# A change to a kernel

A Trainium2 kernel in raw Bass. Each change is traced through the code before it is run; then its result is given, and at the end why.

## The inputs

The reference program's inputs, by name, type and shape:

~~~text
r_dense_x: float32 [1024, 13]
r_discrete_x: int32 [1024, 26]
L0_rec_lin_emb: float32 [26, 100000, 1]
L0_rec_emb_W: float32 [26, 100000, 16]
L0_rec_dense_W: float32 [13, 1]
L0_rec_dense_b: float32 [1]
L0_rec_W1: float32 [429, 1024]
L0_rec_b1: float32 [1024]
L0_rec_bn1_g: float32 [1024]
L0_rec_bn1_b: float32 [1024]
L0_rec_W2: float32 [1024, 512]
L0_rec_b2: float32 [512]
L0_rec_bn2_g: float32 [512]
L0_rec_bn2_b: float32 [512]
L0_rec_W3: float32 [512, 256]
L0_rec_b3: float32 [256]
L0_rec_bn3_g: float32 [256]
L0_rec_bn3_b: float32 [256]
L0_rec_Wout: float32 [256, 1]
L0_rec_bout: float32 [1]
L0_rec_dense_proj: float32 [13, 16]
L0_rec_cin_W0: float32 [128, 39, 39]
L0_rec_cin_W1: float32 [128, 128, 39]
L0_rec_cin_W2: float32 [128, 128, 39]
L0_rec_cin_out_W: float32 [384, 1]
L0_rec_cin_out_b: float32 [1]
~~~

## The kernel

This version passes the check below.

~~~python
import concourse.bass as bass
from concourse import mybir
from contextlib import ExitStack
import math
P = 128
B = 1024
NS = 26
ND = 13
N = NS + ND
D = 16
V = 100000
F = 128
NT = B // P
NPAIR = NT // 2
DG = 4
NG = D // DG
CW = DG * P
NCH = 2 * NG
ROT = 21
RPT = 3
KT = ROT // RPT
KR = RPT * N
KQ = 2 * N
SLOT = N + 1
XR = 2 * SLOT + 1
EW = SLOT * D
DIN = NS * D + ND
H1, H2, H3 = 1024, 512, 256
K0, K1, K2, K3 = 4, H1 // P, H2 // P, H3 // P
KLAST = DIN - (K0 - 1) * P
PW = 2 * P
ROWS = [K1, K1, K1, K2, K2, K2, K3, K3, K3, K3]
AT = [sum(ROWS[:i]) for i in range(len(ROWS) + 1)]
NPRM = AT[-1]
WO = AT[9]
RSQ = 1.0 / math.sqrt(1.0 + 1e-5)
RING = 8
NW = 96
PLAN = {(c, 2): ("xt", c + 2) for c in range(NCH)} | {(c, 5): ("x3", c + 2) for c in range(NCH)}
PLAN |= {(c, 3): ("dn", (c + 2) // NG) for c in (NG - 2, 2 * NG - 2)}
PLAN |= {(3, 0): ("out", 1, 0), (3, 3): ("out", 1, 1), (3, 4): ("out", 1, 2), (3, 6): ("out", 1, 3),
         (4, 0): ("out", 1, 4), (4, 3): ("out", 1, 5), (4, 4): ("out", 1, 6), (4, 6): ("out", 1, 7),
         (5, 6): ("out", 2, 0), (6, 0): ("out", 2, 1), (6, 4): ("out", 2, 2), (6, 6): ("out", 2, 3),
         (7, 4): ("out", 3, 0), (7, 6): ("out", 3, 1)}
SPLITS = {(4, 2): (1, 0, K1 // 2), (5, 1): (1, K1 // 2, K1 // 2), (7, 1): (2, 0, K2)}
SW = N + ROT - 2
TB = 11
SELW = (KT + 1) * KR
def build(nc, dense_x, discrete_x, lin_emb, emb_W, dense_W, dense_b, W1, b1, g1, be1, W2, b2, g2, be2,
          W3, b3, g3, be3, Wout, bout, dense_proj, cin_W0, cin_W1, cin_W2, cin_out_W, cin_out_b,
          consts, out):
    fp32 = mybir.dt.float32
    fr = mybir.dt.float32r
    i32 = mybir.dt.int32
    ALU = mybir.AluOpType
    ACT = mybir.ActivationFunctionType
    AX = mybir.AxisListType
    emb_rows = emb_W.rearrange("f v d -> (f v) d")
    lin_rows = lin_emb.rearrange("f v d -> (f v) d")
    with ExitStack() as ctx:
        def sb(name, shape, dt=fp32):
            return ctx.enter_context(nc.sbuf_tensor(name, shape, dt))
        def pb(name, shape, dt=fp32):
            return ctx.enter_context(nc.psum_tensor(name, shape, dt))
        def sem(name):
            return ctx.enter_context(nc.semaphore(name))
        ident = sb("ident", [P, P])
        identr = sb("identr", [P, P], fr)
        sel = sb("sel", [XR, KT + 1, KR], fr)
        ones = sb("ones", [P, 1])
        cinw = sb("cinw", [P, 3])
        prm = sb("prm", [P, NPRM])
        scale = sb("scale", [P, K1 + K2 + K3])
        shift = sb("shift", [P, K1 + K2 + K3])
        scalars = sb("scalars", [P, 3])
        bias = sb("bias", [P, 1])
        proj = sb("proj", [P, ND, D])
        dW = sb("dW", [P, ND])
        Vx = sb("Vx", [P, NW])
        AH = sb("AH", [KR, KT, P], fr)
        AL = sb("AL", [KR, KT, P], fr)
        BH = sb("BH", [KR, KT, P], fr)
        BL = sb("BL", [KR, KT, P], fr)
        W1H = sb("W1H", [P, K0, H1], fr)
        W2H = sb("W2H", [P, K1, H2], fr)
        W3H = sb("W3H", [P, K2, H3], fr)
        with ExitStack() as early:
            d1raw, d2raw, d3raw = [early.enter_context(nc.sbuf_tensor(name, shape, fp32)) for name, shape in (
                ("d1raw", [P, K0, H1]), ("d2raw", [P, K1, H2]), ("d3raw", [P, K2, H3]))]
        W1L = sb("W1L", [P, K0, H1], fr)
        W2L = sb("W2L", [P, K1, H2], fr)
        W3L = sb("W3L", [P, K2, H3], fr)
        A0H = sb("A0H", [P, K0, PW], fr)
        A0L = sb("A0L", [P, K0, PW], fr)
        idx = sb("idx", [P, NT, NS], i32)
        idx_emb = sb("idx_emb", [P, 2, NS], i32)
        idx_lin = sb("idx_lin", [P, 2, NS], i32)
        dns = sb("dns", [P, NT, ND])
        L = sb("L", [P, 2, NS])
        lin = sb("lin", [P, NPAIR, 2, NS])
        dlin = sb("dlin", [P, NT, ND])
        E = [sb(f"E{p}", [P, EW]) for p in range(2)]
        EE = [sb(f"EE{p}", [P, D, XR], fr) for p in range(2)]
        XT = [sb(f"XT{p}", [XR, CW], fr) for p in range(2)]
        X3 = [sb(f"X3{p}", [KR, CW]) for p in range(2)]
        Q = [sb(f"Q{s}", [KR, CW]) for s in range(4)]
        A0 = sb("A0", [P, K0, P])
        lsum = sb("lsum", [P, NT])
        dsum = sb("dsum", [P, NT])
        base = sb("base", [P, NT])
        res = sb("res", [P, NT])
        with ExitStack() as early:
            def eb(name, shape, dt=fp32):
                return early.enter_context(nc.sbuf_tensor(name, shape, dt))
            cst = eb("cst", [XR, SELW])
            prm_rows = eb("prm_rows", [NPRM, P])
            byrow = eb("byrow", [P, N * (SW + 1)])
            bycol = eb("bycol", [P, N * (SW + 1)])
            rotw = eb("rotw", [P, ROT, N])
            w0raw = eb("w0raw", [P, N * N])
            w2col = eb("w2col", [P, NW])
        QH = [sb(f"QH{s}", [KR, CW], fr) for s in range(RING)]
        QL = [sb(f"QL{s}", [KR, CW], fr) for s in range(RING)]
        with ExitStack() as early:
            raw = eb("raw", [P, 2 * F * N])
        w2raw, w1raw = raw[:, 0:F * N], raw[:, F * N:2 * F * N]
        x1 = sb("x1", [P, CW])
        A1 = sb("A1", [P, K1, PW])
        A1H = sb("A1H", [P, K1, PW], fr)
        A1L = sb("A1L", [P, K1, PW], fr)
        A2, A2H, A2L = A1[:, 0:K2, :], A1H[:, 0:K2, :], A1L[:, 0:K2, :]
        A3 = sb("A3", [P, K3, NPAIR, PW])
        red = sb("red", [P, NT, P])
        redc = sb("redc", [P, P])
        psS = [pb(f"psS{s}", [P, 512]) for s in range(2)]
        psR = [pb(f"psR{s}", [P, 512]) for s in range(2)]
        psA = [pb(f"psA{s}", [P, 512]) for s in range(2)]
        psB = [pb(f"psB{s}", [P, 512]) for s in range(2)]
        idx_in = sem("idx_in")
        w2_in = sem("w2_in")
        w1_in = sem("w1_in")
        w0_in = sem("w0_in")
        cinw_in = sem("cinw_in")
        prm_in = sem("prm_in")
        id_in = sem("id_in")
        cst_in = sem("cst_in")
        small_in = sem("small_in")
        d1_in = sem("d1_in")
        d2_in = sem("d2_in")
        d3_in = sem("d3_in")
        emb_in = [sem(f"emb_in{p}") for p in range(2)]
        lin_in = sem("lin_in")
        out_st = sem("out_st")
        pool_step = sem("pool_step")
        pool_go = sem("pool_go")
        lin_done = sem("lin_done")
        ones_set = sem("ones_set")
        prm_ps = sem("prm_ps")
        prm_sb = sem("prm_sb")
        aff = sem("aff")
        aff_done = sem("aff_done")
        w2_col = sem("w2_col")
        v_ps = sem("v_ps")
        v_sb = sem("v_sb")
        t_ps = sem("t_ps")
        sq_done = sem("sq_done")
        rotw_done = sem("rotw_done")
        rt_ps = sem("rt_ps")
        rt_hi = sem("rt_hi")
        rt_lo = sem("rt_lo")
        sel_done = sem("sel_done")
        wh_done = sem("wh_done")
        wl_done = sem("wl_done")
        prod_done = sem("prod_done")
        hi_done = sem("hi_done")
        lo_done = sem("lo_done")
        st_full = sem("st_full")
        st_free = sem("st_free")
        rot_full = sem("rot_full")
        mul_done = sem("mul_done")
        qh_done = sem("qh_done")
        ql_done = sem("ql_done")
        acc_done = sem("acc_done")
        x1_done = sem("x1_done")
        xy_done = sem("xy_done")
        red_done = sem("red_done")
        tot_done = sem("tot_done")
        in_h = sem("in_h")
        in_l = sem("in_l")
        act_h = sem("act_h")
        act_l = sem("act_l")
        fin_ps = sem("fin_ps")
        fin_sb = sem("fin_sb")
        block = ctx.enter_context(nc.Block())
        jobs = [("xt", 0), ("dn", 0), ("x3", 0), ("xt", 1), ("x3", 1)]
        before = len(jobs)
        jobs += [PLAN[c, k] for c in range(NCH) for k in range(KT) if (c, k) in PLAN]
        job = {name: n for n, name in enumerate(jobs)}
        STP = len(jobs) - before
        last_jobs = [x for x in jobs if x[0] == "out" or x[1] < (NCH if x[0] != "dn" else 2)]
        last_job = {name: n for n, name in enumerate(last_jobs)}
        assert STP % 2 == 0
        assert all(job[kind, n + m] - STP <= job[kind, n]
                   for kind, n, m in (("xt", 0, NCH), ("xt", 1, NCH), ("x3", 0, NCH), ("x3", 1, NCH), ("dn", 0, 2)))
        def number(i, name):
            return (last_job if isinstance(i, int) and i == NPAIR - 1 else job)[name]
        def emptied(i, *name):
            return STP * i + number(i, name) + 1
        @block.sync
        def _(sp):
            sp.dma_start(idx[:, :, :], discrete_x.rearrange("(p t) f -> p t f", t=NT)).then_inc(idx_in, 16)
            sp.dma_start(w2raw, cin_W2.rearrange("g f m -> g (f m)")).then_inc(w2_in, 16)
            sp.dma_start(w0raw[:, :], cin_W0.rearrange("f m n -> f (m n)")).then_inc(w0_in, 16)
            sp.dma_start(ident[:, :], consts[:, SELW:SELW + P]).then_inc(id_in, 16)
            sp.dma_start(w1raw, cin_W1.rearrange("f c n -> f (c n)")).then_inc(w1_in, 16)
            sp.dma_start(cst[:, :], consts[0:XR, 0:SELW]).then_inc(cst_in, 16)
            sp.dma_start(dns[:, :, :], dense_x.rearrange("(p t) f -> p t f", t=NT)).then_inc(small_in, 16)
            sp.dma_start(proj[:, :, :].rearrange("p j d -> p (j d)"),
                         dense_proj.rearrange("j d -> (j d)").partition_broadcast(P)).then_inc(small_in, 16)
            sp.dma_start(d1raw[:, 0:K0 - 1, :],
                         W1[0:(K0 - 1) * P, :].rearrange("(k p) n -> p k n", p=P)).then_inc(d1_in, 16)
            sp.dma_start(d1raw[0:KLAST, K0 - 1, :], W1[(K0 - 1) * P:DIN, :]).then_inc(d1_in, 16)
            sp.dma_start(d2raw[:, :, :], W2.rearrange("(k p) n -> p k n", p=P)).then_inc(d2_in, 16)
            sp.dma_start(d3raw[:, :, :], W3.rearrange("(k p) n -> p k n", p=P)).then_inc(d3_in, 16)
            sp.dma_start(dW[:, :], dense_W.rearrange("j o -> (j o)").partition_broadcast(P)).then_inc(small_in, 16)
            for j, src in enumerate((dense_b, bout, cin_out_b)):
                sp.dma_start(scalars[:, j:j + 1], src.partition_broadcast(P)).then_inc(small_in, 16)
            sp.wait_ge(fin_sb, 1)
            sp.dma_start(out.rearrange("(p t) o -> p (t o)", t=NT), res[:, :]).then_inc(out_st, 16)
            sp.wait_ge(out_st, 16)
        @block.gpsimd
        def _(pool):
            def gather(dst, idx_col, rows, f, done):
                pool.indirect_dma_start(dst, None, rows, bass.IndirectOffsetOnAxis(ap=idx_col, axis=0),
                                        element_offset=f * V * rows.shape[1]).then_inc(done, 16)
            def gather_lin(dst):
                for p in range(2):
                    for f in range(NS):
                        gather(dst[:, p, f:f + 1], idx_lin[:, p, f:f + 1], lin_rows, f, lin_in)
            def gather_emb_next(i, copied):
                for p in range(2):
                    pool.wait_ge(emb_in[p], 16 * NS * i + 16 * NS)
                nc.gpsimd.tensor_copy(idx_emb[:, :, :], idx[:, bass.ds(2 * i + 2, 2), :]).then_inc(pool_step, 1)
                pool.wait_ge(pool_step, copied)
                for p in range(2):
                    pool.wait_ge(lo_done, 2 * i + p + 1)
                    pool.wait_ge(st_free, emptied(i, "dn", p))
                    pool.sem_inc(pool_go, 1)
                    for f in range(NS):
                        gather(E[p][:, f * D:(f + 1) * D], idx_emb[:, p, f:f + 1], emb_rows, f, emb_in[p])
            pool.wait_ge(idx_in, 16)
            nc.gpsimd.tensor_copy(idx_emb[:, :, :], idx[:, 0:2, :]).then_inc(pool_step, 1)
            nc.gpsimd.tensor_copy(idx_lin[:, :, :], idx[:, 0:2, :]).then_inc(pool_step, 1)
            pool.wait_ge(pool_step, 2)
            for p in range(2):
                for f in range(NS):
                    gather(E[p][:, f * D:(f + 1) * D], idx_emb[:, p, f:f + 1], emb_rows, f, emb_in[p])
            sub = nc.gpsimd.tensor_tensor
            pool.wait_ge(wh_done, 1)
            sub(W1L[:, 0:K0 - 1, :], d1raw[:, 0:K0 - 1, :], W1H[:, 0:K0 - 1, :].bitcast(fp32),
                ALU.subtract)
            sub(W1L[0:KLAST, K0 - 1, :], d1raw[0:KLAST, K0 - 1, :],
                W1H[0:KLAST, K0 - 1, :].bitcast(fp32), ALU.subtract).then_inc(wl_done, 1)
            pool.wait_ge(wh_done, 2)
            sub(W2L[:, :, :], d2raw[:, :, :], W2H[:, :, :].bitcast(fp32), ALU.subtract).then_inc(wl_done, 1)
            pool.wait_ge(wh_done, 3)
            sub(W3L[:, :, :], d3raw[:, :, :], W3H[:, :, :].bitcast(fp32), ALU.subtract).then_inc(wl_done, 1)
            gather_emb_next(0, 3)
            gather_lin(L)
            with pool.Fori(1, NPAIR - 1) as i:
                gather_emb_next(i, 3 * i + 1)
                pool.wait_ge(lin_in, 2 * 16 * NS * i)
                nc.gpsimd.tensor_copy(lin[:, bass.ds(i - 1, 1), :, :].rearrange("p a t f -> p (a t) f"),
                                      L[:, :, :]).then_inc(pool_step, 1)
                nc.gpsimd.tensor_copy(idx_lin[:, :, :], idx[:, bass.ds(2 * i, 2), :]).then_inc(pool_step, 1)
                pool.wait_ge(pool_step, 3 * i + 3)
                pool.sem_inc(pool_go, 1)
                gather_lin(L)
            pool.wait_ge(lin_in, 2 * 16 * NS * (NPAIR - 1))
            nc.gpsimd.tensor_copy(lin[:, NPAIR - 2, :, :], L[:, :, :]).then_inc(lin_done, 1)
            nc.gpsimd.tensor_copy(idx_lin[:, :, :], idx[:, 2 * NPAIR - 2:2 * NPAIR, :]).then_inc(pool_step, 1)
            pool.wait_ge(pool_step, 3 * (NPAIR - 1) + 1)
            gather_lin(lin[:, NPAIR - 1, :, :])
        def rt_bank(r):
            which, k = divmod(r, KT)
            ring = ([psR[0], psR[1], psS[0]], [psA[0], psB[0], psA[1], psB[1]])[which]
            return ring[k % len(ring)], r - len(ring) if k >= len(ring) else None
        @block.tensor
        def _(pe):
            mm = nc.tensor.matmul
            def rotations(which):
                pe.wait_ge(rotw_done, which + 1)
                for k in range(KT):
                    r = which * KT + k
                    bank, before = rt_bank(r)
                    if before is not None:
                        pe.wait_ge(rt_lo, before + 1)
                    nc.tensor.transpose(bank[0:KR, 0:P],
                                        rotw[:, RPT * k:RPT * k + RPT, :].rearrange("c r i -> c (r i)"),
                                        ident[:, :]).then_inc(rt_ps, 1)
            pe.wait_ge(w2_col, 1)
            pe.wait_ge(w2_in, 16)
            w2v = w2raw.rearrange("g (f m) -> g m f", m=N)
            for m in range(N):
                last = mm(psS[1][:, m:m + NW], w2v[:, m, :], w2col[:, :], start=True, stop=True)
            last.then_inc(v_ps, 1)
            pe.wait_ge(id_in, 16)
            rotations(0)
            pe.wait_ge(v_sb, 1)
            pe.wait_ge(w1_in, 16)
            w1v = w1raw.rearrange("f (c n) -> f n c", n=N)
            tb = [psA[0], psB[0], psA[1], psB[1]]
            for n in range(N):
                j = n % TB * SLOT
                last = mm(tb[n // TB][:, j:j + NW], w1v[:, n, :], Vx[:, :], start=True, stop=True)
                if (n + 1) % TB == 0 or n + 1 == N:
                    last.then_inc(t_ps, 1)
            pe.wait_ge(prm_in, 16 * len(ROWS))
            pe.wait_ge(rt_lo, KT)
            nc.tensor.transpose(psS[0][:, 0:NPRM], prm_rows[:, :], ident[0:NPRM, 0:NPRM]).then_inc(prm_ps, 1)
            def stage_bank(i, *name):
                n = number(i, name)
                if n >= 2:
                    pe.wait_ge(st_free, STP * i + n - 1)
                return psS[n % 2]
            def x_transpose(i, c):
                p, g = c // NG % 2, c % NG
                if g == 0:
                    pe.wait_ge(lo_done, 2 * i + c // NG + 1)
                ps = stage_bank(i, "xt", c)
                for d in range(DG):
                    last = mm(ps[0:XR, d * P:(d + 1) * P], EE[p][:, g * DG + d, :], identr[:, :],
                              start=True, stop=True)
                last.then_inc(st_full, 1)
            def dnn_transpose(i, t):
                ps = stage_bank(i, "dn", t)
                for k in range(K0):
                    last = nc.tensor.transpose(ps[:, k * P:(k + 1) * P], E[t % 2][:, k * P:(k + 1) * P], ident[:, :])
                last.then_inc(st_full, 1)
            def x_copies(i, c):
                pe.wait_ge(st_free, emptied(i, "xt", c))
                ps = stage_bank(i, "x3", c)
                mm(ps[0:KR, :], sel[:, KT, :], XT[c % 2][:, :], start=True, stop=True).then_inc(st_full, 1)
            def rotate(i, c, k):
                r = KT * c + k
                if k == 0:
                    pe.wait_ge(st_free, emptied(i, "xt", c))
                if r >= 2:
                    pe.wait_ge(mul_done, KT * NCH * i + r - 1)
                mm(psR[r % 2][0:KR, :], sel[:, k, :], XT[c % 2][:, :], start=True, stop=True).then_inc(rot_full, 1)
            def products(i, c, k):
                pe.wait_ge(ql_done, KT * (NCH * i + c) + k + 1)
                ka = KQ if k == KT - 1 else KR
                q = (KT * c + k) % RING
                h, l = QH[q][:, :], QL[q][:, :]
                first, lastk = k == 0, k == KT - 1
                mm(psA[c % 2][:, :], AH[0:ka, k, :], h[0:ka, :], start=first, stop=False)
                mm(psA[c % 2][:, :], AH[0:ka, k, :], l[0:ka, :], start=False, stop=False)
                mm(psA[c % 2][:, :], AL[0:ka, k, :], h[0:ka, :], start=False, stop=lastk)
                mm(psB[c % 2][:, :], BH[:, k, :], h, start=first, stop=False)
                mm(psB[c % 2][:, :], BH[:, k, :], l, start=False, stop=False)
                last = mm(psB[c % 2][:, :], BL[:, k, :], h, start=False, stop=lastk)
                if lastk:
                    last.then_inc(acc_done, 1)
            def outputs(i, n, m):
                kk = (K0, K1, K2)[n - 1]
                wh, wl, xh, xl = {1: (W1H, W1L, A0H, A0L), 2: (W2H, W2L, A1H, A1L), 3: (W3H, W3L, A2H, A2L)}[n]
                if m == 0:
                    pe.wait_ge(wl_done, n)
                    if n == 1:
                        pe.wait_ge(in_l, 2 * i + 2)
                    else:
                        pe.wait_ge(act_l, 3 * i + n)
                ps = stage_bank(i, "out", n, m)
                for k in range(kk):
                    rows = KLAST if n == 1 and k == K0 - 1 else P
                    w, v = wh[0:rows, k, m * P:(m + 1) * P], wl[0:rows, k, m * P:(m + 1) * P]
                    mm(ps[:, 0:PW], w, xh[0:rows, k, :], start=k == 0, stop=False)
                    mm(ps[:, 0:PW], w, xl[0:rows, k, :], start=False, stop=False)
                    last = mm(ps[:, 0:PW], v, xh[0:rows, k, :], start=False, stop=k == kk - 1)
                last.then_inc(st_full, 1)
            pe.wait_ge(sel_done, 2)
            pe.wait_ge(prm_sb, 1)
            x_transpose(0, 0)
            dnn_transpose(0, 0)
            x_copies(0, 0)
            x_transpose(0, 1)
            x_copies(0, 1)
            rotate(0, 0, 0)
            rotate(0, 0, 1)
            rotations(1)
            for k in range(2, KT):
                rotate(0, 0, k)
            pe.wait_ge(rt_lo, 2 * KT)
            run = {"xt": x_transpose, "dn": dnn_transpose, "x3": x_copies, "out": outputs}
            def pair(i, final):
                for c in range(NCH):
                    for k in range(KT):
                        if not (final and c + 1 == NCH):
                            rotate(i, c + 1, k)
                        products(i, c, k)
                        what, *which = PLAN.get((c, k), (None,))
                        if what == "out" or what and not (final and c + 2 >= NCH):
                            run[what](i, *which)
                        if final and c + 1 == NCH and k < NT - 2:
                            if k == 0:
                                pe.wait_ge(mul_done, KT * NT * NG)
                            logits(psR[0], k).then_inc(fin_ps, 1)
            def logits(bank, t):
                for k in range(K3):
                    mm(bank[:, t:t + 1], A3[:, k, t // 2, t % 2 * P:(t % 2 + 1) * P],
                       prm[:, WO + k:WO + k + 1], start=k == 0, stop=False)
                pe.wait_ge(tot_done, (t + 1) * (NG - 1))
                return mm(bank[:, t:t + 1], red[:, t, :], ones[:, :], start=False, stop=True)
            with pe.Fori(0, NPAIR - 1) as i:
                pair(i, False)
            pair(NPAIR - 1, True)
            pe.wait_ge(st_free, emptied(NPAIR - 1, "out", 3, K3 - 1))
            for t in (NT - 2, NT - 1):
                logits(psR[1], t).then_inc(fin_ps, 1)
        @block.scalar
        def _(act):
            for m in (2, 1, 0):
                act.dma_start(cinw[:, m:m + 1], cin_out_W[m * P:(m + 1) * P, :]).then_inc(cinw_in, 16)
            rows = [b1, g1, be1, b2, g2, be2, b3, g3, be3]
            for j, src in enumerate(rows):
                act.dma_start(prm_rows[AT[j]:AT[j + 1], :], src.rearrange("(m p) -> m p", p=P)).then_inc(prm_in, 16)
            act.dma_start(prm_rows[WO:WO + K3, :], Wout.rearrange("(m p) o -> m (p o)", p=P)).then_inc(prm_in, 16)
            copy = nc.scalar.copy
            act.wait_ge(ones_set, 1)
            act.wait_ge(cinw_in, 48)
            copy(w2col[:, 0:1], cinw[:, 2:3]).then_inc(w2_col, 1)
            copy(Vx[:, N:SLOT], cinw[:, 1:2])
            rows_of = byrow[:, 0:N * SW].rearrange("c (m n) -> c m n", n=SW)
            cols_of = bycol[:, 0:N * SW].rearrange("c (m n) -> c m n", n=SW)
            def square(src, n0):
                n = src.shape[1]
                turned = src.rearrange("c n m -> c m n")
                copy(rows_of[:, n0:n0 + n, 0:N], src)
                copy(rows_of[:, n0:n0 + n, N:SW], src[:, :, 0:SW - N])
                last = copy(cols_of[:, :, n0:n0 + n], turned)
                w = min(n, SW - N - n0)
                if w > 0:
                    last = copy(cols_of[:, :, N + n0:N + n0 + w], turned[:, :, 0:w])
                return last
            def high_rotations(which):
                for r in range(which * KT, (which + 1) * KT):
                    act.wait_ge(rt_ps, r + 1)
                    copy((AH, BH)[which][:, r % KT, :], rt_bank(r)[0][0:KR, 0:P]).then_inc(rt_hi, 1)
            act.wait_ge(w0_in, 16)
            square(w0raw[:, :].rearrange("c (n m) -> c n m", m=N), 0).then_inc(sq_done, 1)
            act.wait_ge(id_in, 16)
            copy(identr[:, :], ident[:, :]).then_inc(sel_done, 1)
            act.wait_ge(v_ps, 1)
            copy(Vx[:, 0:N], psS[1][:, 0:N]).then_inc(v_sb, 1)
            high_rotations(0)
            act.wait_ge(cst_in, 16)
            copy(sel[:, :, :].rearrange("r k m -> r (k m)"), cst[:, :]).then_inc(sel_done, 1)
            act.wait_ge(rotw_done, 1)
            for j, ps in enumerate([psA[0], psB[0], psA[1], psB[1]]):
                n = min(TB, N - j * TB)
                act.wait_ge(t_ps, j + 1)
                bank = ps[:, 0:n * SLOT].rearrange("c (n m) -> c n m", m=SLOT)
                copy(rotw[:, ROT - 1, j * TB:j * TB + n], bank[:, :, N])
                last = square(bank[:, :, 0:N], j * TB)
            last.then_inc(sq_done, 1)
            act.wait_ge(prm_ps, 1)
            copy(prm[:, :], psS[0][:, 0:NPRM]).then_inc(prm_sb, 1)
            def high_weights(layer):
                if layer == 1:
                    act.wait_ge(d1_in, 32)
                    copy(W1H[:, 0:K0 - 1, :], d1raw[:, 0:K0 - 1, :])
                    copy(W1H[0:KLAST, K0 - 1, :], d1raw[0:KLAST, K0 - 1, :]).then_inc(wh_done, 1)
                elif layer == 2:
                    act.wait_ge(d2_in, 16)
                    copy(W2H[:, :, :], d2raw[:, :, :]).then_inc(wh_done, 1)
                else:
                    act.wait_ge(d3_in, 16)
                    copy(W3H[:, :, :], d3raw[:, :, :]).then_inc(wh_done, 1)
            def full(i, *name):
                n = number(i, name)
                act.wait_ge(st_full, STP * i + n + 1)
                return psS[n % 2]
            def split_high(i, t):
                p = t % 2
                act.wait_ge(emb_in[p], 16 * NS * (i + t // 2 + 1))
                act.wait_ge(prod_done, 2 * i + t + 1)
                nc.scalar.copy(EE[p][:, :, 0:SLOT],
                               E[p][:, :].rearrange("b (n d) -> b d n", d=D)).then_inc(hi_done, 1)
            def round_high(i, c, k):
                r = KT * c + k
                act.wait_ge(mul_done, KT * NCH * i + r + 1)
                copy(QH[r % RING][:, :], Q[r % 4][:, :]).then_inc(qh_done, 1)
            def empty_xt(i, c):
                copy(XT[c % 2][:, :], full(i, "xt", c)[0:XR, :]).then_inc(st_free, 1)
            def empty_x3(i, c):
                copy(X3[c % 2][:, :], full(i, "x3", c)[0:KR, :]).then_inc(st_free, 1)
            def empty_dnn(i, t):
                ps = full(i, "dn", t)
                if t:
                    act.wait_ge(in_l, 2 * i + t)
                copy(A0[:, :, :].rearrange("a k b -> a (k b)"), ps[:, :]).then_inc(st_free, 1)
            def high_dnn_input(i, t):
                p = t % 2
                act.wait_ge(st_free, emptied(i, "dn", t))
                copy(A0H[:, :, p * P:(p + 1) * P], A0[:, :, :]).then_inc(in_h, 1)
            def relu(i, n, m):
                o = (0, K1, K1 + K2)[n - 1] + m
                if n == 3:
                    dst = A3[:, m, bass.ds(i, 1), :].rearrange("c a b -> c (a b)")
                else:
                    dst = (A1, A2)[n - 1][:, m, :]
                nc.scalar.activation(dst, full(i, "out", n, m)[:, 0:PW], ACT.Relu, bias=shift[:, o:o + 1],
                                     scale=scale[:, o:o + 1]).then_inc(st_free, 1)
            def high_activations(i, n, m0, mt):
                act.wait_ge(st_free, emptied(i, "out", n, m0 + mt - 1))
                src, dst = ((A1, A1H), (A2, A2H))[n - 1]
                copy(dst[:, m0:m0 + mt, :], src[:, m0:m0 + mt, :]).then_inc(act_h, 1)
            run = {"xt": empty_xt, "dn": empty_dnn, "x3": empty_x3, "out": relu}
            act.wait_ge(ones_set, 2)
            split_high(0, 0)
            empty_xt(0, 0)
            empty_dnn(0, 0)
            empty_x3(0, 0)
            empty_xt(0, 1)
            empty_x3(0, 1)
            round_high(0, 0, 0)
            round_high(0, 0, 1)
            high_rotations(1)
            for k in range(2, KT):
                round_high(0, 0, k)
                if k == 2:
                    high_dnn_input(0, 0)
            for layer in (1, 2, 3):
                high_weights(layer)
            act.wait_ge(aff_done, 1)
            def pair(i, final):
                def empty(c, k):
                    what, *which = PLAN.get((c, k), (None,))
                    if what == "out" or what and not (final and c + 2 >= NCH):
                        run[what](i, *which)
                for c in range(NCH):
                    for k in range(KT):
                        if not (final and c + 1 == NCH):
                            round_high(i, c + 1, k)
                        if k == 1 and c + 3 in (NG, 2 * NG) and not (final and c + 3 == 2 * NG):
                            split_high(i, (c + 3) // NG)
                        if k:
                            empty(c, k - 1)
                        if (c, k) in SPLITS:
                            high_activations(i, *SPLITS[c, k])
                        if k == 5 and PLAN.get((c, 3), ("",))[0] == "dn" and not (final and c + 2 >= NCH):
                            high_dnn_input(i, (c + 2) // NG)
                    act.wait_ge(acc_done, NCH * i + c + 1)
                    if final and c + 1 == NCH:
                        act.wait_ge(red_done, NCH * i + c)
                    copy(x1[:, :], psA[c % 2][:, :]).then_inc(x1_done, 1)
                    empty(c, KT - 1)
            with act.Fori(0, NPAIR - 1) as i:
                pair(i, False)
            pair(NPAIR - 1, True)
        @block.vector
        def _(dve):
            tt = nc.vector.tensor_tensor
            nc.vector.memset(w2col[:, :], 0.0)
            nc.vector.memset(Vx[:, :], 0.0)
            nc.vector.memset(ones[:, :], 1.0).then_inc(ones_set, 1)
            dve.wait_ge(ones_set, 1)
            for p in range(2):
                nc.vector.memset(E[p][:, DIN:SLOT * D - ND * D], 0.0)
                last = nc.vector.tensor_copy(EE[p][:, :, XR - 1:XR], ones[:, :].rearrange("p (a b) -> p a b", a=1).broadcast_to([P, D, 1]))
            last.then_inc(ones_set, 1)
            rows_of = byrow[:, :].rearrange("c (i j) -> c j i", i=N)
            cols_of = bycol[:, :].rearrange("c (i j) -> c j i", i=N)
            def rotations(which):
                dve.wait_ge(sq_done, which + 1)
                nc.vector.tensor_copy(rotw[:, 0, :], rows_of[:, 0, :])
                tt(rotw[:, 1:ROT - 1, :], rows_of[:, 1:ROT - 1, :], cols_of[:, 1:ROT - 1, :],
                   ALU.add).then_inc(rotw_done, 1)
            def low_rotations(which):
                lo, hi = ((AL, AH), (BL, BH))[which]
                for r in range(which * KT, (which + 1) * KT):
                    dve.wait_ge(rt_hi, r + 1)
                    tt(lo[:, r % KT, :], rt_bank(r)[0][0:KR, 0:P], hi[:, r % KT, :].bitcast(fp32),
                       ALU.subtract).then_inc(rt_lo, 1)
            nc.vector.memset(rotw[:, ROT - 1, :], 0.0)
            rotations(0)
            low_rotations(0)
            def dense_parts(i, t):
                p = t % 2
                x = dns[:, bass.ds(2 * i + t, 1), :].rearrange("b a j -> b (a j)")
                nc.vector.tensor_copy(E[p][:, NS * D:DIN], x)
                tt(E[p][:, (NS + 1) * D:].rearrange("b (j d) -> b j d", d=D),
                   dns[:, bass.ds(2 * i + t, 1), :].rearrange("b a j -> b j a").broadcast_to([P, ND, D]),
                   proj[:, :, :], ALU.mult).then_inc(prod_done, 1)
            def split_low(i, t):
                p = t % 2
                dve.wait_ge(hi_done, 2 * i + t + 1)
                tt(EE[p][:, :, SLOT:2 * SLOT], E[p][:, :].rearrange("b (n d) -> b d n", d=D),
                   EE[p][:, :, 0:SLOT].bitcast(fp32), ALU.subtract).then_inc(lo_done, 1)
            def multiply(i, c, k):
                r = KT * c + k
                if k == 0:
                    dve.wait_ge(st_free, emptied(i, "x3", c))
                if r >= 4:
                    dve.wait_ge(ql_done, KT * NCH * i + r - 3)
                dve.wait_ge(rot_full, KT * NCH * i + r + 1)
                tt(Q[r % 4][:, :], psR[r % 2][0:KR, :], X3[c % 2][:, :], ALU.mult).then_inc(mul_done, 1)
            def subtract(i, c, k):
                r = KT * c + k
                dve.wait_ge(qh_done, KT * NCH * i + r + 1)
                tt(QL[r % RING][:, :], Q[r % 4][:, :], QH[r % RING][:, :].bitcast(fp32),
                   ALU.subtract).then_inc(ql_done, 1)
            def chunk_products(i, c, between):
                for k in range(KT):
                    if k:
                        multiply(i, c, k)
                    if k:
                        subtract(i, c, k - 1)
                    between(k)
                subtract(i, c, KT - 1)
            def chunk_sum(i, c):
                dve.wait_ge(x1_done, NCH * i + c + 1)
                nc.vector.scalar_tensor_tensor(x1[:, :], psB[c % 2][:, :], cinw[:, 0:1], x1[:, :],
                                               ALU.add, ALU.mult).then_inc(xy_done, 1)
                dve.wait_ge(xy_done, NCH * i + c + 1)
                total = red[:, bass.ds(2 * i + c // NG, 1), :].rearrange("c a b -> c (a b)")
                part = total if c % NG == 0 else redc[:, :]
                nc.vector.tensor_reduce(part, x1[:, :].rearrange("c (d b) -> c b d", d=DG), AX.X,
                                        ALU.add).then_inc(red_done, 1)
                if c % NG:
                    dve.wait_ge(red_done, NCH * i + c + 1)
                    tt(total, total, redc[:, :], ALU.add).then_inc(tot_done, 1)
            def low_dnn_input(i, t):
                dve.wait_ge(in_h, 2 * i + t + 1)
                s = slice(t % 2 * P, (t % 2 + 1) * P)
                tt(A0L[:, :, s], A0[:, :, :], A0H[:, :, s].bitcast(fp32), ALU.subtract).then_inc(in_l, 1)
            def low_activations(i, piece, n, m0, mt):
                dve.wait_ge(act_h, 3 * i + piece + 1)
                x, h, l = ((A1, A1H, A1L), (A2, A2H, A2L))[n - 1]
                tt(l[:, m0:m0 + mt, :], x[:, m0:m0 + mt, :], h[:, m0:m0 + mt, :].bitcast(fp32),
                   ALU.subtract).then_inc(act_l, 1)
            dve.wait_ge(small_in, 6 * 16)
            dense_parts(0, 0)
            split_low(0, 0)
            rotations(1)
            multiply(0, 0, 0)
            multiply(0, 0, 1)
            subtract(0, 0, 0)
            low_rotations(1)
            for k in range(2, KT):
                multiply(0, 0, k)
                subtract(0, 0, k - 1)
                if k == 3:
                    low_dnn_input(0, 0)
            subtract(0, 0, KT - 1)
            dve.wait_ge(prm_sb, 1)
            o = 0
            steps = 0
            for l, m in enumerate((K1, K2, K3)):
                nc.vector.tensor_scalar(scale[:, o:o + m], prm[:, AT[3 * l + 1]:AT[3 * l + 2]], RSQ, None,
                                        ALU.mult).then_inc(aff, 1)
                dve.wait_ge(aff, steps + 1)
                tt(shift[:, o:o + m], prm[:, AT[3 * l]:AT[3 * l + 1]], scale[:, o:o + m], ALU.mult).then_inc(aff, 1)
                dve.wait_ge(aff, steps + 2)
                last = tt(shift[:, o:o + m], shift[:, o:o + m], prm[:, AT[3 * l + 2]:AT[3 * l + 3]], ALU.add)
                last.then_inc(aff_done if l == 2 else aff, 1)
                steps += 3 if l < 2 else 2
                o += m
            def pair(i, final):
                for c in range(NCH):
                    t = (c + 3) // NG
                    def between(k):
                        if c + 3 in (NG, 2 * NG) and not (final and t == 2):
                            if k == 0:
                                dense_parts(i, t)
                            if k == 2:
                                split_low(i, t)
                        if (c, k) in SPLITS:
                            low_activations(i, list(SPLITS).index((c, k)), *SPLITS[c, k])
                        if k == 6 and PLAN.get((c, 3), ("",))[0] == "dn" and not (final and c + 2 >= NCH):
                            low_dnn_input(i, (c + 2) // NG)
                    if final and c + 1 == NCH:
                        for k in range(KT):
                            between(k)
                    else:
                        chunk_products(i, c + 1, between)
                    if not (final and c + 2 >= NCH):
                        multiply(i, c + 2, 0)
                    chunk_sum(i, c)
            multiply(0, 1, 0)
            with dve.Fori(0, NPAIR - 1) as i:
                pair(i, False)
            pair(NPAIR - 1, True)
            dve.wait_ge(lin_done, 1)
            dve.wait_ge(lin_in, 2 * 16 * NS * NPAIR)
            nc.vector.tensor_reduce(lsum[:, :], lin[:, :, :, :].rearrange("b q t f -> b (q t) f"), AX.X,
                                    ALU.add).then_inc(aff, 1)
            tt(dlin[:, :, :], dns[:, :, :], dW[:, :].rearrange("b (a j) -> b a j", a=1).broadcast_to([P, NT, ND]),
               ALU.mult).then_inc(aff, 1)
            nc.vector.tensor_reduce(bias[:, :], scalars[:, :], AX.X, ALU.add).then_inc(aff, 1)
            dve.wait_ge(aff, steps + 3)
            nc.vector.tensor_reduce(dsum[:, :], dlin[:, :, :], AX.X, ALU.add).then_inc(aff, 1)
            dve.wait_ge(aff, steps + 4)
            nc.vector.scalar_tensor_tensor(base[:, :], lsum[:, :], bias[:, 0:1], dsum[:, :], ALU.add,
                                           ALU.add).then_inc(aff, 1)
            dve.wait_ge(aff, steps + 5)
            dve.wait_ge(fin_ps, NT - 2)
            tt(res[:, 0:NT - 2], psR[0][:, 0:NT - 2], base[:, 0:NT - 2], ALU.add)
            dve.wait_ge(fin_ps, NT)
            tt(res[:, NT - 2:NT], psR[1][:, NT - 2:NT], base[:, NT - 2:NT], ALU.add).then_inc(fin_sb, 1)
def _consts():
    import numpy as np
    c = np.zeros((P, SELW + P), np.float32)
    slot = [f if f < NS else f + 1 for f in range(N)]
    for k in range(KT + 1):
        for j in range(RPT):
            for i in range(N):
                col = k * KR + j * N + i
                rot = RPT * k + j
                if k < KT and rot == ROT - 1:
                    c[XR - 1, col] = 1.0
                    continue
                f = slot[(i + rot) % N] if k < KT else slot[i]
                c[f, col] = c[SLOT + f, col] = 1.0
    c[:, SELW:] = np.eye(P, dtype=np.float32)
    return c
_INS = ["r_dense_x", "r_discrete_x"] + ["L0_rec_" + n for n in (
    "lin_emb", "emb_W", "dense_W", "dense_b", "W1", "b1", "bn1_g", "bn1_b", "W2", "b2", "bn2_g", "bn2_b",
    "W3", "b3", "bn3_g", "bn3_b", "Wout", "bout", "dense_proj", "cin_W0", "cin_W1", "cin_W2",
    "cin_out_W", "cin_out_b")]
def kernel(**inputs):
    import numpy as _np
    import concourse.bacc as _bacc
    from concourse import mybir as _mybir
    from concourse.bass_utils import run_bass_kernel_spmd as _run
    nc = _bacc.Bacc("TRN2", target_bir_lowering=False, num_devices=1)
    arrays, args = {}, []
    for name in _INS + ["consts"]:
        a = _consts() if name == "consts" else _np.ascontiguousarray(inputs[name])
        arrays[f"in_{name}"] = a
        args.append(nc.dram_tensor(f"in_{name}", a.shape, _mybir.dt.from_np(a.dtype), kind="ExternalInput").ap())
    args.append(nc.dram_tensor("out_0", (B, 1), _mybir.dt.float32, kind="ExternalOutput").ap())
    build(nc, *args)
    r = _run(nc, [arrays], core_ids=[0])
    return r.results[0]["out_0"]
~~~

## The check

Each version is built for the chip and then run in the instruction-level simulator with its race detector on. The run must end, and the outputs must be finite and agree with the reference within bounds. A version can fail by a data race, a semaphore race, a deadlock, NaN or inf, wrong values, a read of memory that it has not written, or a refusal by the build. The simulator fills memory that was never written with NaN and refuses most reads of bytes that still belong to an earlier tile. The race detector takes semaphore waits and drains, with what follows from them, as order. Queue order serves between TensorE's matmuls and transposes, except in the row-tile case below; on another engine it does not order a compute instruction's write after an earlier compute instruction's read, whatever the distance. It also counts as data races, when nothing orders them, two engines on one PSUM bank and 32-partition quadrant, reads included; two matmuls from different row tiles of one tiling mode into one bank and quadrant; and two Pool instructions in which different Q7 cores both read or both write the same 16 partitions, the cores being counted from each operand's start partition. A wait on an engine's compute instruction covers its earlier compute instructions. Most reads of SBUF or PSUM bytes last written under another tensor's name are refused, padding included.

## Change 1, to the kernel above

~~~diff
--- before.py
+++ after.py
@@ -34,7 +34,9 @@
 NPRM = AT[-1]
 WO = AT[9]
 RSQ = 1.0 / math.sqrt(1.0 + 1e-5)
-RING = 8
+LA = 4
+RING = 7
+assert RING > LA and (NCH * KT) % RING == 0
 NW = 96
 PLAN = {(c, 2): ("xt", c + 2) for c in range(NCH)} | {(c, 5): ("x3", c + 2) for c in range(NCH)}
 PLAN |= {(c, 3): ("dn", (c + 2) // NG) for c in (NG - 2, 2 * NG - 2)}
@@ -288,9 +290,9 @@
         @block.tensor
         def _(pe):
             mm = nc.tensor.matmul
-            def rotations(which):
+            def rotations(which, tiles):
                 pe.wait_ge(rotw_done, which + 1)
-                for k in range(KT):
+                for k in tiles:
                     r = which * KT + k
                     bank, before = rt_bank(r)
                     if before is not None:
@@ -305,7 +307,7 @@
                 last = mm(psS[1][:, m:m + NW], w2v[:, m, :], w2col[:, :], start=True, stop=True)
             last.then_inc(v_ps, 1)
             pe.wait_ge(id_in, 16)
-            rotations(0)
+            rotations(0, range(KT))
             pe.wait_ge(v_sb, 1)
             pe.wait_ge(w1_in, 16)
             w1v = w1raw.rearrange("f (c n) -> f n c", n=N)
@@ -383,29 +385,33 @@
             pe.wait_ge(prm_sb, 1)
             x_transpose(0, 0)
             dnn_transpose(0, 0)
+            rotations(1, range(4))
             x_copies(0, 0)
-            x_transpose(0, 1)
-            x_copies(0, 1)
             rotate(0, 0, 0)
             rotate(0, 0, 1)
-            rotations(1)
-            for k in range(2, KT):
+            rotations(1, range(4, KT))
+            x_transpose(0, 1)
+            rotate(0, 0, 2)
+            x_copies(0, 1)
+            for k in range(3, LA):
                 rotate(0, 0, k)
             pe.wait_ge(rt_lo, 2 * KT)
             run = {"xt": x_transpose, "dn": dnn_transpose, "x3": x_copies, "out": outputs}
             def pair(i, final):
                 for c in range(NCH):
                     for k in range(KT):
-                        if not (final and c + 1 == NCH):
-                            rotate(i, c + 1, k)
+                        ahead = KT * c + k + LA
+                        if not (final and ahead >= KT * NCH):
+                            rotate(i, *divmod(ahead, KT))
                         products(i, c, k)
                         what, *which = PLAN.get((c, k), (None,))
                         if what == "out" or what and not (final and c + 2 >= NCH):
                             run[what](i, *which)
-                        if final and c + 1 == NCH and k < NT - 2:
-                            if k == 0:
+                        if final and c + 1 == NCH and KT - LA <= k < KT - 1:
+                            if k == KT - LA:
                                 pe.wait_ge(mul_done, KT * NT * NG)
-                            logits(psR[0], k).then_inc(fin_ps, 1)
+                            for t in (2 * (k - KT + LA), 2 * (k - KT + LA) + 1):
+                                logits(psR[0], t).then_inc(fin_ps, 1)
             def logits(bank, t):
                 for k in range(K3):
                     mm(bank[:, t:t + 1], A3[:, k, t // 2, t % 2 * P:(t % 2 + 1) * P],
@@ -443,19 +449,34 @@
                 if w > 0:
                     last = copy(cols_of[:, :, N + n0:N + n0 + w], turned[:, :, 0:w])
                 return last
-            def high_rotations(which):
-                for r in range(which * KT, (which + 1) * KT):
+            def high_rotations(which, tiles):
+                for r in (which * KT + k for k in tiles):
                     act.wait_ge(rt_ps, r + 1)
                     copy((AH, BH)[which][:, r % KT, :], rt_bank(r)[0][0:KR, 0:P]).then_inc(rt_hi, 1)
+            def high_weights(layer, k, m):
+                raw, high, tiles, loaded, by = {1: (d1raw, W1H, K0, d1_in, 32), 2: (d2raw, W2H, K1, d2_in, 16),
+                                                3: (d3raw, W3H, K2, d3_in, 16)}[layer]
+                rows = KLAST if layer == 1 and k == K0 - 1 else P
+                act.wait_ge(loaded, by)
+                last = copy(high[0:rows, k:k + m, :], raw[0:rows, k:k + m, :])
+                if k + m == tiles:
+                    last.then_inc(wh_done, 1)
+            def split_high(i, t):
+                p = t % 2
+                act.wait_ge(emb_in[p], 16 * NS * (i + t // 2 + 1))
+                act.wait_ge(prod_done, 2 * i + t + 1)
+                nc.scalar.copy(EE[p][:, :, 0:SLOT],
+                               E[p][:, :].rearrange("b (n d) -> b d n", d=D)).then_inc(hi_done, 1)
             act.wait_ge(w0_in, 16)
             square(w0raw[:, :].rearrange("c (n m) -> c n m", m=N), 0).then_inc(sq_done, 1)
             act.wait_ge(id_in, 16)
             copy(identr[:, :], ident[:, :]).then_inc(sel_done, 1)
             act.wait_ge(v_ps, 1)
             copy(Vx[:, 0:N], psS[1][:, 0:N]).then_inc(v_sb, 1)
-            high_rotations(0)
+            high_rotations(0, range(KT))
             act.wait_ge(cst_in, 16)
             copy(sel[:, :, :].rearrange("r k m -> r (k m)"), cst[:, :]).then_inc(sel_done, 1)
+            high_weights(1, 0, 1)
             act.wait_ge(rotw_done, 1)
             for j, ps in enumerate([psA[0], psB[0], psA[1], psB[1]]):
                 n = min(TB, N - j * TB)
@@ -463,30 +484,18 @@
                 bank = ps[:, 0:n * SLOT].rearrange("c (n m) -> c n m", m=SLOT)
                 copy(rotw[:, ROT - 1, j * TB:j * TB + n], bank[:, :, N])
                 last = square(bank[:, :, 0:N], j * TB)
+                if j == 0:
+                    high_weights(1, 1, 1)
+                elif j == 1:
+                    act.wait_ge(ones_set, 2)
+                    split_high(0, 0)
             last.then_inc(sq_done, 1)
             act.wait_ge(prm_ps, 1)
             copy(prm[:, :], psS[0][:, 0:NPRM]).then_inc(prm_sb, 1)
-            def high_weights(layer):
-                if layer == 1:
-                    act.wait_ge(d1_in, 32)
-                    copy(W1H[:, 0:K0 - 1, :], d1raw[:, 0:K0 - 1, :])
-                    copy(W1H[0:KLAST, K0 - 1, :], d1raw[0:KLAST, K0 - 1, :]).then_inc(wh_done, 1)
-                elif layer == 2:
-                    act.wait_ge(d2_in, 16)
-                    copy(W2H[:, :, :], d2raw[:, :, :]).then_inc(wh_done, 1)
-                else:
-                    act.wait_ge(d3_in, 16)
-                    copy(W3H[:, :, :], d3raw[:, :, :]).then_inc(wh_done, 1)
             def full(i, *name):
                 n = number(i, name)
                 act.wait_ge(st_full, STP * i + n + 1)
                 return psS[n % 2]
-            def split_high(i, t):
-                p = t % 2
-                act.wait_ge(emb_in[p], 16 * NS * (i + t // 2 + 1))
-                act.wait_ge(prod_done, 2 * i + t + 1)
-                nc.scalar.copy(EE[p][:, :, 0:SLOT],
-                               E[p][:, :].rearrange("b (n d) -> b d n", d=D)).then_inc(hi_done, 1)
             def round_high(i, c, k):
                 r = KT * c + k
                 act.wait_ge(mul_done, KT * NCH * i + r + 1)
@@ -517,22 +526,22 @@
                 src, dst = ((A1, A1H), (A2, A2H))[n - 1]
                 copy(dst[:, m0:m0 + mt, :], src[:, m0:m0 + mt, :]).then_inc(act_h, 1)
             run = {"xt": empty_xt, "dn": empty_dnn, "x3": empty_x3, "out": relu}
-            act.wait_ge(ones_set, 2)
-            split_high(0, 0)
             empty_xt(0, 0)
             empty_dnn(0, 0)
+            high_rotations(1, range(4))
             empty_x3(0, 0)
+            high_rotations(1, range(4, KT))
+            round_high(0, 0, 0)
             empty_xt(0, 1)
+            round_high(0, 0, 1)
             empty_x3(0, 1)
-            round_high(0, 0, 0)
-            round_high(0, 0, 1)
-            high_rotations(1)
-            for k in range(2, KT):
+            high_dnn_input(0, 0)
+            high_weights(1, 2, 1)
+            for k in range(2, LA):
                 round_high(0, 0, k)
-                if k == 2:
-                    high_dnn_input(0, 0)
-            for layer in (1, 2, 3):
-                high_weights(layer)
+                high_weights(1, 3, 1) if k == 2 else high_weights(2, 0, 4)
+            high_weights(2, 4, 4)
+            high_weights(3, 0, 4)
             act.wait_ge(aff_done, 1)
             def pair(i, final):
                 def empty(c, k):
@@ -541,8 +550,9 @@
                         run[what](i, *which)
                 for c in range(NCH):
                     for k in range(KT):
-                        if not (final and c + 1 == NCH):
-                            round_high(i, c + 1, k)
+                        ahead = KT * c + k + LA
+                        if not (final and ahead >= KT * NCH):
+                            round_high(i, *divmod(ahead, KT))
                         if k == 1 and c + 3 in (NG, 2 * NG) and not (final and c + 3 == 2 * NG):
                             split_high(i, (c + 3) // NG)
                         if k:
@@ -552,8 +562,6 @@
                         if k == 5 and PLAN.get((c, 3), ("",))[0] == "dn" and not (final and c + 2 >= NCH):
                             high_dnn_input(i, (c + 2) // NG)
                     act.wait_ge(acc_done, NCH * i + c + 1)
-                    if final and c + 1 == NCH:
-                        act.wait_ge(red_done, NCH * i + c)
                     copy(x1[:, :], psA[c % 2][:, :]).then_inc(x1_done, 1)
                     empty(c, KT - 1)
             with act.Fori(0, NPAIR - 1) as i:
@@ -577,15 +585,15 @@
                 nc.vector.tensor_copy(rotw[:, 0, :], rows_of[:, 0, :])
                 tt(rotw[:, 1:ROT - 1, :], rows_of[:, 1:ROT - 1, :], cols_of[:, 1:ROT - 1, :],
                    ALU.add).then_inc(rotw_done, 1)
-            def low_rotations(which):
+            def low_rotations(which, tiles):
                 lo, hi = ((AL, AH), (BL, BH))[which]
-                for r in range(which * KT, (which + 1) * KT):
+                for r in (which * KT + k for k in tiles):
                     dve.wait_ge(rt_hi, r + 1)
                     tt(lo[:, r % KT, :], rt_bank(r)[0][0:KR, 0:P], hi[:, r % KT, :].bitcast(fp32),
                        ALU.subtract).then_inc(rt_lo, 1)
             nc.vector.memset(rotw[:, ROT - 1, :], 0.0)
             rotations(0)
-            low_rotations(0)
+            low_rotations(0, range(KT))
             def dense_parts(i, t):
                 p = t % 2
                 x = dns[:, bass.ds(2 * i + t, 1), :].rearrange("b a j -> b (a j)")
@@ -611,14 +619,6 @@
                 dve.wait_ge(qh_done, KT * NCH * i + r + 1)
                 tt(QL[r % RING][:, :], Q[r % 4][:, :], QH[r % RING][:, :].bitcast(fp32),
                    ALU.subtract).then_inc(ql_done, 1)
-            def chunk_products(i, c, between):
-                for k in range(KT):
-                    if k:
-                        multiply(i, c, k)
-                    if k:
-                        subtract(i, c, k - 1)
-                    between(k)
-                subtract(i, c, KT - 1)
             def chunk_sum(i, c):
                 dve.wait_ge(x1_done, NCH * i + c + 1)
                 nc.vector.scalar_tensor_tensor(x1[:, :], psB[c % 2][:, :], cinw[:, 0:1], x1[:, :],
@@ -644,16 +644,13 @@
             dense_parts(0, 0)
             split_low(0, 0)
             rotations(1)
+            low_rotations(1, range(4))
             multiply(0, 0, 0)
-            multiply(0, 0, 1)
-            subtract(0, 0, 0)
-            low_rotations(1)
-            for k in range(2, KT):
+            low_rotations(1, range(4, KT))
+            for k in range(1, LA):
                 multiply(0, 0, k)
                 subtract(0, 0, k - 1)
-                if k == 3:
-                    low_dnn_input(0, 0)
-            subtract(0, 0, KT - 1)
+            low_dnn_input(0, 0)
             dve.wait_ge(prm_sb, 1)
             o = 0
             steps = 0
@@ -680,15 +677,14 @@
                             low_activations(i, list(SPLITS).index((c, k)), *SPLITS[c, k])
                         if k == 6 and PLAN.get((c, 3), ("",))[0] == "dn" and not (final and c + 2 >= NCH):
                             low_dnn_input(i, (c + 2) // NG)
-                    if final and c + 1 == NCH:
-                        for k in range(KT):
-                            between(k)
-                    else:
-                        chunk_products(i, c + 1, between)
-                    if not (final and c + 2 >= NCH):
-                        multiply(i, c + 2, 0)
+                    for k in range(KT):
+                        ahead = KT * c + k + LA
+                        if not (final and ahead >= KT * NCH):
+                            multiply(i, *divmod(ahead, KT))
+                        if not (final and ahead > KT * NCH):
+                            subtract(i, *divmod(ahead - 1, KT))
+                        between(k)
                     chunk_sum(i, c)
-            multiply(0, 1, 0)
             with dve.Fori(0, NPAIR - 1) as i:
                 pair(i, False)
             pair(NPAIR - 1, True)
~~~

### Trace

1. Hunks in order.
 - Constants: `LA = 4`, `RING = 7` (was 8), plus an assert. This touches the count of QH and QL, and every tensor allocated after them.
 - PE `rotations(which, tiles)`: reads rotw, writes psA/psB/psR/psS, increments rt_ps.
 - PE prelude: reordered, rotating ahead only to r=3.
 - PE `pair`: lookahead 4; logits run two per trip on psR[0].
 - ACT `high_rotations`, `high_weights(layer, k, m)`, `split_high`: moved and cut up (W1H..W3H, wh_done, EE, hi_done).
 - ACT prelude order, and the lookahead in its `pair`; the red_done wait is removed (x1).
 - DVE `low_rotations(which, tiles)`; `chunk_products` is removed; lookahead in the prelude and `pair` (Q, QL, mul_done, ql_done).

2. Constants. NCH=8 and KT=7, so 56 % 7 = 0 and 7 > 4; the assert holds. Slot continuity: r=56 of one pair is r=0 of the next, 56 % 7 = 0 and 56 % 4 = 0 for Q. The indexing is consistent.

3. Is QH/QL reuse safe with 7 slots? `round_high` for r writes QH[r%7], last read by `products` r-7 and `subtract` r-7. It waits for mul_done r; `multiply` r waits for rot_full r; `rotate` r is issued on PE after `products` r-5. A wait on a compute instruction covers its engine's earlier compute instructions, so `products` r-7 is covered. `subtract` r-7 precedes `multiply` r on DVE. The reuse closes.

4. The RING change also moves memory. `cst … w2col` are allocated in an `early` stack and released, and `QH`, `QL` are then allocated over that space. `raw` comes after QH and QL, is released, and x1 and the following tensors go over it. Is the released space truly reused? Without reuse the live tensors would need more: weights H and L 72 KiB, the three d-raws 36, the early group 32, QH/QL 28, raw 39, A1/A1H/A1L 24, AH..BL 14, EE 10, plus A0H/A0L, A3, Q, XT, X3, E and red at about 41. That is well above the roughly 208 KiB that the Trainium skill (SBUF page) gives as usable. The in-place `sub(W1L…, d1raw…)` relies on the same reuse.

5. Bytes per partition of the early group, in order:
 - cst: SELW = 8*117 = 936 words = 3744, ending at 3744.
 - prm_rows: 512, ending at 4256.
 - byrow: SW=58, 39*59*4 = 9204, ending at 13460; bycol ends at 22664.
 - rotw: 21*39*4 = 3276, ending at 25940.
 - w0raw: 39*39*4 = 6084, occupying 25940 to 32024.
 - w2col: 384, occupying 32024 to 32408.
 
 QH and QL take 512*4 = 2048 each. Before: 16*2048 = 32768, which covers 32408, so `raw` began above the whole early group. After: 14*2048 = 28672. `raw` now begins at 28672, below the ends of w0raw and w2col. Padding of the early tensors could only push w0raw and w2col further up. The overlap is at least 32408-28672 = 3736 bytes.

6. Are the overlapping tensors live together? `w2raw` is the first 128*39*4 = 19968 bytes of raw, so it covers 28672 to 48640, including the tail of w0raw and all of w2col, on all 128 partitions. The writers:
 - `sp.dma_start(w2raw, …).then_inc(w2_in, 16)`
 - `sp.dma_start(w0raw[:, :], …).then_inc(w0_in, 16)`, next on the same queue with no wait between
 - `nc.vector.memset(w2col[:, :], 0.0)` at the start of DVE, with no wait, and ACT `copy(w2col[:, 0:1], …)` after ones_set and cinw_in only.
 
 The Trainium skill (DMA page) states that two DMAs, even on one queue, are not ordered in their writes without a completion semaphore wait. The w2raw and w0raw writes therefore hit the same bytes with nothing ordering them. The w2col memset against the w2raw DMA is likewise unordered: the sync queue waits for nothing from DVE. This is a data race in the first instructions, on every schedule.

7. What follows if it ran on? PE reads `w2v[:, m, :]` and `w2col` in the first matmul loop while their bytes hold one another's data, and ACT `square` reads w0raw. These reads would be refused as bytes of another name, or give wrong numbers. They come after the writes of step 6.

8. PE prelude: `rotations(1, range(4))` waits for rotw_done 2. DVE gives it after `split_low(0,0)` and sq_done 2. ACT reaches sq_done 2 after `split_high(0,0)`, which needs ones_set 2, the first gathers and prod_done 1; DVE reaches prod_done 1 after `low_rotations(0)`, fed by `high_rotations(0)` earlier on ACT. No cycle. Banks psA/psB were read by ACT's squares before sq_done 2, so the order closes; tiles 4 to 6 wait for rt_lo through `before`.

9. PE loop: `rotate` r waits for mul_done 56i+r-1, which frees psR[r%2]. At pair 0, r=4 needs 3, and the DVE prelude gives 4. The last ahead in a non-final pair is 59, c=8, and ("xt",8) and ("x3",8) are in PLAN. psA[c%2] reuse: `products(c,0)` waits for `subtract` 7c, which DVE issues in trip c-1 at k=4, after `chunk_sum(c-2)`. This closes. In the final pair the logits start at k=3; the last `multiply` (r=55) is at k=2, so mul_done 224 is reached; t runs 0..5, making fin_ps 6 = NT-2.

10. DVE loop: `multiply` r=4 waits for ql_done 1, from the prelude's `subtract` 0. For r=59 of pair i the wait is 56i+56, met by `subtract` 55. `subtract` trails by one and finishes at r=55 in the final pair. No stall.

11. Is the removed red_done wait missed? In the final c=7, ACT runs `round_high` for r=53..55, each waiting for a `multiply` issued after `chunk_sum(6)`, so x1 is free before the copy. It closes.

12. Weights: wh_done is incremented at (1,3), (2,4..7) and (3,0..3), three times in order; (1,3) uses KLAST=45 rows as the subtraction does. Every tile is written before Pool reads it. This closes.

13. Ranking. The rescheduling holds in every count traced. The smaller ring drops raw onto w0raw and w2col while all three are in use. The unordered writes of step 6 come before any of the reads of step 7, so the forecast is a data race found near the start, with a refused read of foreign bytes as the lesser possibility.

Verdict before the run: it fails with a data race (chance of passing: 4 in 100).

### Result

The version failed with a data race.

~~~text
RaceCondition: Single-core race (core 0)
WRITE(raw) without proper synchronization with prior op WRITE(w2col) which is DVE instruction #1, but this WRITE is only synchronized with DVE instructions through #0. The current op is SDMA packets on HWDGE queue of SP (qSPDynamicHW) engines 0,1,2,3,4,5,6,7,8,9,10,11,12,13,14,15 (#1 on engine 0).
Prior Instruction I-3989 : DVE Memset out=[dt.float32@w2col_set:[[96, 128], [1, 96]]] mode=Const constant=0 
Current Instruction I-53 :  SP DMACopy out=[dt.float32@raw_set:[[9984, 128], [1, 4992]]] in=[dt.float32@in_L0_rec_cin_W2_set:[[4992, 128], [1, 4992]]] queue=qSPDynamicHW mode=Copy oob_is_err=True cce_op=AluOpType.bypass single_packet=False ant_dge_precooked=True  update:S[w2_in]+=16
~~~

## Trying a fix

Step 6 found this fault. The current op, I-53, is the unwaited load of `w2raw`, which writes `raw`. The prior op, I-3989, is the DVE memset of `w2col`, DVE instruction #1, while the load is synchronized only through #0. `RING = 7` drops `raw` by 4096 bytes. The repair puts live-late bytes there: `red`, exactly 4096 bytes, also lifts it off `w0raw`.

~~~diff
--- before.py
+++ after.py
@@ -124,4 +124,5 @@
         QH = [sb(f"QH{s}", [KR, CW], fr) for s in range(RING)]
         QL = [sb(f"QL{s}", [KR, CW], fr) for s in range(RING)]
+        red = sb("red", [P, NT, P])
         with ExitStack() as early:
             raw = eb("raw", [P, 2 * F * N])
@@ -133,5 +134,4 @@
         A2, A2H, A2L = A1[:, 0:K2, :], A1H[:, 0:K2, :], A1L[:, 0:K2, :]
         A3 = sb("A3", [P, K3, NPAIR, PW])
-        red = sb("red", [P, NT, P])
         redc = sb("redc", [P, P])
         psS = [pb(f"psS{s}", [P, 512]) for s in range(2)]
~~~

`raw` starts at 14*2048 + 4096 = 32768 again, where it stood in the passing kernel, above `w2col`. The live total does not grow. The new risk is `red` over the tail of `w0raw` and over `w2col`; DVE first writes `red` after `x1_done`, which follows PE's reads of `w2col` and ACT's square of `w0raw` through waits. The prelude and the lookahead of 4 close when recounted. A hidden schedule fault remains possible. Chance of passing: 88 in 100.

The patched version passed the check.

The pass confirms that the byte overlap was the fault the check met; the patched version was not run on a chip. The patch cures it: `raw` starts at 32768, clear of `w0raw` and `w2col`, and no wait is added. It gives up no part of the new schedule and keeps `RING = 7`. The try's "The live total does not grow" holds only for the tensors that stay after `raw` is released. While `raw` is allocated, `red` now lies below it, so `raw` ends at 72704 bytes from the start of the early group, as in the passing kernel, against 68608 in change 1. An unused 4096-byte tensor before `raw` would also serve; `raw` would end at the same place, but 4096 more bytes would stay taken after its release. The hunks were not tested singly.

## Why change 1 failed

The ring size was also the spacer. Before the change, 16 × 2048 = 32768 bytes of `QH` and `QL` kept `raw` above the released early group's end, 32408 without padding, so the unwaited loads and the memset wrote separate bytes.

The rule that decides the case comes from the statement of the check: semaphore waits and drains count as order, and SP had waited for nothing from DVE.

A chip would be harmed: by the code's addresses `w2col` and the end of `w0raw` share bytes with `w2raw` while all are needed, and the Trainium skill says that two DMAs on one queue are not ordered.

The trace in hindsight. Steps 5 and 6 decided it, and both hold: the recount, again without padding, gives the same ends for every early tensor. The result bears out step 4's reading that released space is reused. The patched version keeps the new schedule, so its pass also bears out steps 8 to 12 under the check. The other race named in step 6, `w2raw` against `w0raw`, was not reported by itself; in the patched version `w0raw` ends at 32024 without padding, below `raw` at 32768.

To carry over. When a change shrinks buffers that are allocated over a released group, re-add both sides in bytes: what is allocated next may slide down onto tensors of the group that are still in use, with no wait between them.
